# A change to a kernel

A Trainium2 kernel in Tile for eight cores. Each change is traced through the code before it is run; then its result is given, and at the end why.

## The inputs

From the reference program:

~~~python
kernel_name = 'mk_decoder_preln_d1_seqx_r4_ea51df'
~~~

The reference program's inputs, by name, type and shape, before any split over the cores:

~~~text
x: bfloat16 [4, 1024, 256]
ctx_1024: bfloat16 [4, 64, 256]
L0_attn_W_qkv: bfloat16 [256, 768]
L0_attn_b_qkv: bfloat16 [768]
L0_attn_W_out: bfloat16 [256, 256]
L0_attn_b_out: bfloat16 [256]
L0_xattn_Wq: bfloat16 [256, 256]
L0_xattn_bq: bfloat16 [256]
L0_xattn_Wk: bfloat16 [256, 256]
L0_xattn_bk: bfloat16 [256]
L0_xattn_Wv: bfloat16 [256, 256]
L0_xattn_bv: bfloat16 [256]
L0_xattn_Wo: bfloat16 [256, 256]
L0_xattn_bo: bfloat16 [256]
L0_ffn_W_fc: bfloat16 [1024, 256]
L0_ffn_ln_w: bfloat16 [1024]
L0_ffn_ln_b: bfloat16 [1024]
L0_ffn_W_proj: bfloat16 [256, 1024]
~~~

## The kernel

This version passes the check below.

~~~python
import numpy as np
import concourse.bass as bass
from concourse import mybir
F32 = mybir.dt.float32
BF16 = mybir.dt.bfloat16
ACTF = mybir.ActivationFunctionType
ALU = mybir.AluOpType
AXX = mybir.AxisListType.X
P = 128
E = 256
H = 16
D = 16
HID = 1024
LN_EPS = 1e-5
ALL8 = ("core_a", "core_b", "hbm")
def input_shard_spec():
    return {
        "x": (("core_a", "core_b"), "hbm", None),
        "ctx_1024": (("core_a", "core_b"), None, None),
        "L0_ffn_W_fc": (ALL8, None),
        "L0_ffn_W_proj": (None, ALL8),
        "L0_ffn_ln_w": (ALL8,),
        "L0_ffn_ln_b": (ALL8,),
    }
def peer(arm, src_rank, dst_rank):
    from concourse.libnrt import PhysicalAddress, get_dma_mask_from_physical, logical_to_physical_core_id
    base = arm.logical - arm.logical % 8
    src = logical_to_physical_core_id(base + src_rank, arm.node_id_4)
    dst = logical_to_physical_core_id(base + dst_rank, arm.node_id_4)
    pa = PhysicalAddress.from_phys(dst, node_id=arm.node_id_4)
    return pa.pnc, pa.rid, get_dma_mask_from_physical(src, dst)
def kernel(tc, ins, outs):
    from contextlib import ExitStack
    with ExitStack() as st:
        build(tc, ins, outs[0], st)
def build(tc, ins, out, st):
    nc = tc.nc
    V, A, T, G = nc.vector, nc.scalar, nc.tensor, nc.gpsimd
    cpool = st.enter_context(tc.tile_pool(name="const", bufs=1))
    wpool = st.enter_context(tc.tile_pool(name="work", bufs=2))
    ppool = st.enter_context(tc.tile_pool(name="probs", bufs=8))
    psS = st.enter_context(tc.tile_pool(name="psS", bufs=2, space=bass.MemoryType.PSUM))
    psO = st.enter_context(tc.tile_pool(name="psO", bufs=1, space=bass.MemoryType.PSUM))
    psM = st.enter_context(tc.tile_pool(name="psM", bufs=2, space=bass.MemoryType.PSUM))
    def misc(shape, dt=F32):
        return psM.tile(shape, dt, name="misc")
    def bigp(shape):
        return psS.tile(shape, F32, name="S")
    def const(shape, dt, name):
        return cpool.tile(shape, dt, name=name)
    A.preload_act_table_set("natural_log_exp_and_others")
    xv = ins["x"][0].rearrange("(p t) d -> p t d", t=4)
    xt = [const([P, n, E], BF16, f"xt{i}") for i, n in enumerate((1, 1, 2))]
    xs = [xt[0][:, 0, :], xt[1][:, 0, :], xt[2][:, 0, :], xt[2][:, 1, :]]
    hm = np.zeros((P, 140), np.float32)
    hm[:, :128] = np.eye(P)
    for p in range(P):
        hm[p, 128 + p // 16] = 1.0
        hm[p, 136 + p // 16 % 4] = 1.0
    import ml_dtypes
    cst_d = nc.inline_tensor(hm.astype(ml_dtypes.bfloat16), name="cst_d")
    cst = const([P, 140], BF16, "cst")
    ident = cst[:, 0:128]
    wq = ins["L0_attn_W_qkv"][:, :].rearrange("(k p) n -> p k n", p=P)
    wqkv = [const([P, 2, E], BF16, f"wqkv{i}") for i in range(3)]
    borow = const([1, E], BF16, "borow")
    nc.sync.dma_start(out=xt[0][:], in_=xv[:, 0:1, :])
    A.dma_start(out=wqkv[0][:], in_=wq[:, :, 0:256])
    nc.sync.dma_start(out=cst[:], in_=cst_d[:, :])
    bqc = const([P, 2], BF16, "bqc")
    A.dma_start(out=bqc[:], in_=ins["L0_attn_b_qkv"][0:256].rearrange("(c p) -> p c", p=P))
    nc.sync.dma_start(out=xt[1][:], in_=xv[:, 1:2, :])
    A.dma_start(out=wqkv[1][:], in_=wq[:, :, 256:512])
    nc.sync.dma_start(out=xt[2][:], in_=xv[:, 2:4, :])
    nc.sync.dma_start(out=wqkv[2][:], in_=wq[:, :, 512:768])
    epsc = const([P, 1], F32, "epsc")
    V.memset(epsc[:], LN_EPS)
    mhalf = const([P, 2], F32, "mhalf")
    ones_b = const([P, P], BF16, "ones_b")
    V.memset(ones_b[:], 1.0)
    ones_f = const([P, P], F32, "ones_f")
    scr = const([P, 512], BF16, "scr")
    V.memset(scr[:], 0.0)
    b2row = const([P, E], BF16, "b2row")
    bqf = const([P, 2], F32, "bqf")
    KV = [const([P, 2, 528], BF16, f"KV{g}") for g in range(4)]
    def Kap(t, c):
        return KV[t // 2][:, t % 2, c * P:(c + 1) * P]
    def Vap(t):
        return KV[t // 2][:, t % 2, 256:528].rearrange("p (h e) -> p h e", e=17)
    mask4 = const([P, 4, P], BF16, "mask4")
    mask8 = const([P, 8, P], BF16, "mask8")
    xnT = [const([P, 2, P], BF16, f"xnT{u}") for u in range(4)]
    Qm = [const([P, 2, 4, P], BF16, f"Qm{u}") for u in range(4)]
    QT = [const([P, 2, P], BF16, f"QT{u}") for u in range(4)]
    def rstd_pool(var, n, rs=None, eps=True):
        if rs is None:
            rs = wpool.tile([P, n], F32, name="ln_rs")
        if eps:
            ve = wpool.tile([P, n], F32, name="ln_ve")
            V.tensor_scalar(ve[:], var, LN_EPS, None, ALU.add)
            var = ve[:]
        G.tensor_tensor(rs[:], var, mhalf[:, :n], ALU.pow)
        return rs
    def stats(t, mv):
        bs = wpool.tile([P, 6], F32, name="u_bs")
        V.bn_stats(bs[:], xs[t])
        V.bn_aggr(mv, bs[:])
    def rstd_act(mv, n):
        lg = wpool.tile([P, n], F32, name="u_lg")
        A.activation(lg[:], mv, ACTF.Ln, bias=epsc[:])
        rs = wpool.tile([P, n], F32, name="u_rs")
        A.activation(rs[:], lg[:], ACTF.Exp, scale=-0.5)
        return rs
    def unit_norm(t, mean, rs):
        xn = wpool.tile([P, E], BF16, name="u_xn")
        V.tensor_scalar(xn[:], xs[t], mean, rs, ALU.subtract, ALU.mult)
        return xn
    def unit_T(t, xn):
        tp = misc([P, 2, P], BF16)
        for k in range(2):
            T.transpose(tp[:, k, :], xn[:, k * P:(k + 1) * P], ident)
        V.tensor_copy(xnT[t][:], tp[:])
    def unit_q(t, q):
        for c in range(2):
            for k in range(2):
                T.matmul(q[:, c * P:(c + 1) * P], lhsT=wqkv[0][:, k, c * P:(c + 1) * P], rhs=xnT[t][:, k, :],
                         start=(k == 0), stop=(k == 1))
    def unit_k(t, kk):
        for c in range(2):
            for k in range(2):
                T.matmul(kk[:, c * P:(c + 1) * P], lhsT=wqkv[1][:, k, c * P:(c + 1) * P], rhs=xnT[t][:, k, :],
                         start=(k == 0), stop=(k == 1))
    def unit_v(t):
        v = misc([P, E])
        for k in range(2):
            T.matmul(v[:], lhsT=xnT[t][:, k, :], rhs=wqkv[2][:, k, :], start=(k == 0), stop=(k == 1))
        V.tensor_copy(Vap(t)[:, :, 0:16], v[:].rearrange("p (h d) -> p h d", d=16))
    def qmask(u, c):
        V.tensor_tensor(Qm[u][:, c], QT[u][:, c, :].unsqueeze(1).to_broadcast([P, 4, P]), mask4[:], ALU.mult)
    def load_w(name):
        t = const([P, 2, E], BF16, "w_" + name)
        nc.sync.dma_start(out=t[:], in_=ins[name][:, :].rearrange("(k p) n -> p k n", p=P))
        return t
    fcs = const([P, E], BF16, "fcs")
    nc.sync.dma_start(out=fcs[:], in_=ins["L0_ffn_W_fc"][:, :])
    pjs = const([P, 2, P], BF16, "pjs")
    nc.sync.dma_start(out=pjs[:], in_=ins["L0_ffn_W_proj"][:, :].rearrange("(k p) h -> p k h", p=P))
    wout = load_w("L0_attn_W_out")
    ctxt = const([64, E], BF16, "ctxt")
    nc.sync.dma_start(out=ctxt[:], in_=ins["ctx_1024"][0])
    wk2 = load_w("L0_xattn_Wk")
    wq2 = load_w("L0_xattn_Wq")
    wv2 = load_w("L0_xattn_Wv")
    wo2 = load_w("L0_xattn_Wo")
    cols = const([P, 6], BF16, "cols")
    lnwb = const([P, 2], BF16, "lnwb")
    G.dma_start(out=cols[:, 0:2], in_=ins["L0_attn_b_qkv"][512:768].rearrange("(c p) -> p c", p=P))
    boutb = const([P, E], BF16, "boutb")
    G.dma_start(out=boutb[:], in_=ins["L0_attn_b_out"][:].unsqueeze(0).to_broadcast([P, E]))
    G.dma_start(out=lnwb[:, 0:1], in_=ins["L0_ffn_ln_w"][:].unsqueeze(1))
    G.dma_start(out=lnwb[:, 1:2], in_=ins["L0_ffn_ln_b"][:].unsqueeze(1))
    def late_loads():
        G.dma_start(out=cols[:, 2:4], in_=ins["L0_xattn_bv"][:].rearrange("(c p) -> p c", p=P))
        G.dma_start(out=cols[:, 4:6], in_=ins["L0_xattn_bq"][:].rearrange("(c p) -> p c", p=P))
        G.dma_start(out=borow[:], in_=ins["L0_xattn_bo"][:].unsqueeze(0))
    W = {}
    def transpose_w(src, name):
        dst = const([P, 2, E], BF16, name)
        tp = misc([P, 2, E], BF16)
        for o in range(2):
            for k in range(2):
                T.transpose(tp[:, k, o * P:(o + 1) * P], src[:, o, k * P:(k + 1) * P], ident)
        V.tensor_copy(dst[:], tp[:])
        return dst
    def prep_x():
        lr = const([P, 2, P], BF16, "lr")
        sc = const([P, 2], F32, "bsc")
        V.tensor_scalar(sc[:], cols[:, 0:2], 1.0 / 16.0, None, ALU.mult)
        for k in range(2):
            V.tensor_scalar(lr[:, k, :], ones_b[:], sc[:, k:k + 1], None, ALU.mult)
        yield 0, .5, 2
        bp = misc([P, E])
        for k in range(2):
            T.matmul(bp[:], lhsT=lr[:, k, :], rhs=wout[:, k, :], start=(k == 0), stop=(k == 1))
        b1 = const([P, E], F32, "b1")
        V.tensor_tensor(b1[:], bp[:], boutb[:], ALU.add)
        W["b1"] = b1
        yield .26, .33, 1
        ctxT = const([P, 2, 2, 64], BF16, "ctxT")
        ctp = misc([P, 2, 64], BF16)
        for k in range(2):
            T.transpose(ctp[:, k, :], ctxt[:, k * P:(k + 1) * P], cst[0:64, 0:64])
        V.tensor_copy(ctxT[:], ctp[:].unsqueeze(2).to_broadcast([P, 2, 2, 64]))
        yield .25, .2, 1
        wkT = transpose_w(wk2, "wkT")
        yield .26, .33, 1
        K2m = const([P, 2, 8, 64], BF16, "K2m")
        k2 = misc([P, 2, 64])
        for c in range(2):
            for k in range(2):
                T.matmul(k2[:, c, :], lhsT=wkT[:, k, c * P:(c + 1) * P], rhs=ctxT[:, k, 0, :],
                         start=(k == 0), stop=(k == 1))
        k2s = const([P, 2, 64], BF16, "k2s")
        V.tensor_copy(k2s[:], k2[:])
        yield .16, .15, 1
        for c in range(2):
            V.tensor_tensor(K2m[:, c], k2s[:, c, :].unsqueeze(1).to_broadcast([P, 8, 64]),
                            mask8[:, :, 0:64], ALU.mult)
            yield 0, .34, 1
        W["wqT"] = transpose_w(wq2, "wqT")
        W["bq2"] = const([P, 2], F32, "bq2f")
        V.tensor_copy(W["bq2"][:], cols[:, 4:6])
        W["K2m"] = K2m
        yield .26, .4, 1
        wvT = transpose_w(wv2, "wvT")
        yield .26, .33, 1
        v2 = misc([P, E])
        for k in range(2):
            T.matmul(v2[:], lhsT=ctxT[:, k, :, :], rhs=wvT[:, k, :], start=(k == 0), stop=(k == 1))
        v2v = v2[:].rearrange("p (pr two d) -> p pr two d", two=2, d=16)
        for i in range(2):
            hs = slice(64 * i, 64 * i + 64)
            V.tensor_copy(V2x[hs, :, i, 0:16], v2v[hs, :, i, :])
        W["V2ok"] = 1
        yield .26, .4, 1
        W["woT"] = transpose_w(wo2, "woT")
        yield .26, .33, 1
        bp = misc([1, E])
        for k in range(2):
            T.matmul(bp[:], lhsT=cols[:, 2 + k:3 + k], rhs=W["woT"][:, k, :], start=(k == 0), stop=(k == 1))
        V.tensor_tensor(b2row[0:1, :], bp[:], borow[:], ALU.add)
        W["b2"] = b2row
        yield .35, .33, 1
    V2x = const([P, 8, 2, 17], BF16, "V2x")
    xb = const([P, 4, E], BF16, "xb")
    asum = const([P, 2], F32, "asum")
    gall = const([P, 8, 2], F32, "gall")
    wsh = const([P, 770], BF16, "wsh")
    wts = const([P, 8, 770], BF16, "wts")
    lnwf = const([P, 2], F32, "lnwf")
    def prep_pool():
        G.memset(V2x[:], 0.0)
        for i in range(2):
            G.memset(V2x[64 * i:64 * i + 64, :, i, 16:17], 1.0)
        G.memset(wsh[:, 512:513], 1.0)
        G.memset(wsh[:, 513:514], -1.0)
        G.tensor_copy(lnwf[:], lnwb[:])
        yield 0, 0, 1
        while "b1" not in W:
            yield 0, 0, 1
        for t in range(4):
            G.tensor_tensor(xb[:, t, :], xs[t], W["b1"][:], ALU.add)
            yield 0, 0, 1
        W["xb"] = 1
    def prep_f(cc):
        V.tensor_reduce(asum[:, 0:1], fcs[:], AXX, ALU.add, apply_absolute_value=True)
        V.tensor_reduce(asum[:, 1:2], pjs[:].rearrange("p a b -> p (a b)"), AXX, ALU.add, apply_absolute_value=True)
        cc.remote_dma_broadcast_einops(gall[:].rearrange("p r w -> p r w"), asum[:], remote_sem=cc.sems[2],
                                       repeat="R p f -> S p R f")
        cc.wait_inc(cc.sems[2], 16, acquire=[gall[:]])
        yield 0, .7, 14
        gsum = const([P, 2], F32, "gsum")
        V.tensor_reduce(gsum[:], gall[:].rearrange("p r w -> p w r"), AXX, ALU.add)
        yield 0, .1, 1
        gm = misc([P, 2])
        T.matmul(gm[:], lhsT=ones_f[:], rhs=gsum[:], start=True, stop=True)
        thr = const([P, 2, 2], F32, "thr")
        V.tensor_scalar(thr[:, :, 0], gm[:], 1.0 / (HID * E), 1e-6, ALU.mult, ALU.add)
        V.tensor_scalar(thr[:, :, 1], thr[:, :, 0], -0.5, None, ALU.mult)
        V.tensor_scalar(thr[:, :, 0], thr[:, :, 0], 0.5, None, ALU.mult)
        yield .1, .4, 1
        tern = []
        for wi, w in enumerate((fcs[:], pjs[:].rearrange("p a b -> p (a b)"))):
            ta = const([P, E], BF16, f"ta{wi}")
            tb = const([P, E], BF16, f"tb{wi}")
            V.tensor_scalar(ta[:], w, thr[:, wi, 1:2], 1.0, ALU.is_ge, ALU.subtract)
            V.tensor_scalar(tb[:], w, thr[:, wi, 0:1], None, ALU.is_gt)
            V.tensor_tensor(tb[:], tb[:], ta[:], ALU.add)
            tern.append(tb)
            yield 0, .6, 2
        tp = misc([P, 2, 2, P], BF16)
        for wi in range(2):
            for k in range(2):
                T.transpose(tp[:, wi, k, :], tern[wi][:, k * P:(k + 1) * P], ident)
        V.tensor_copy(wsh[:, 0:256], tp[:, 0])
        wp0 = const([P, E], BF16, "wp0")
        V.tensor_copy(wp0[:], tp[:, 1])
        yield .26, .4, 1
        G.tensor_scalar(wsh[:, 256:512], wp0[:], lnwf[:, 0:1], None, ALU.mult)
        G.tensor_scalar(wsh[:, 514:770], wp0[:], lnwf[:, 1:2], None, ALU.mult)
        cc.remote_dma_broadcast_einops(wts[:], wsh[:], remote_sem=cc.sems[3], repeat="R p f -> S p R f")
        cc.wait_inc(cc.sems[3], 16, acquire=[wts[:]])
        yield 0, 0, 9
        wsum = const([P, 4, 512], F32, "wsum")
        for t in range(4):
            for k, o in ((0, 256), (1, 514)):
                G.tensor_tensor(wsum[:, t, k * E:(k + 1) * E], wts[:, 2 * t, o:o + 256], wts[:, 2 * t + 1, o:o + 256],
                                ALU.add)
                yield 0, 0, 1
        for a, c in ((0, 1), (2, 3), (0, 2)):
            for k in range(2):
                ks = slice(k * E, (k + 1) * E)
                G.tensor_tensor(wsum[:, a, ks], wsum[:, a, ks], wsum[:, c, ks], ALU.add)
                yield 0, 0, 1
        W["wsum"] = wsum
        yield 0, 0, 1
        for k in range(2):
            col_sum(k)
            yield .5, .35, 2
        for b in range(2):
            add_c0(b)
            yield 0, 0, 1
    def col_sum(k):
        for nm in ("c0", "cs")[k:k + 1]:
            cs = misc([P, E])
            T.matmul(cs[:], lhsT=ones_f[:], rhs=W["wsum"][:, 0, (1 - k) * E:(2 - k) * E], start=True, stop=True)
            W[nm] = const([P, E], F32, nm + "f")
            V.tensor_copy(W[nm][:], cs[:])
    rall = const([P, 8, H], F32, "rall")
    cnt = const([P, 2], F32, "cnt")
    def normalise(O, idx=None):
        Ov = O[:, 0:272].rearrange("p (h e) -> p h e", e=17)
        if idx is None:
            r = wpool.tile([P, H], F32, name="rl")[:]
        else:
            r = rall[:, idx, :]
        V.reciprocal(r, Ov[:, :, 16])
        ao = wpool.tile([P, E], BF16, name="ao")
        V.tensor_tensor(ao[:].rearrange("p (h d) -> p h d", d=16), Ov[:, :, 0:16],
                        r.unsqueeze(2).to_broadcast([P, H, D]), ALU.mult)
        return ao
    def o_sum(b):
        o = wpool.tile([P, 272], F32, name="osum")
        V.tensor_copy(o[:], Ob[b][1][:, 0:272])
        yield
        V.tensor_tensor(o[:], o[:], Ob[b][0][:, 0:272], ALU.add)
        yield o
    def count_safe(j, idxs):
        n = len(idxs) * H
        r = rall[:, idxs[0]:idxs[-1] + 1, :].rearrange("p a h -> p (a h)")
        ok = wpool.tile([P, n], F32, name=f"ok{j}")
        V.tensor_scalar(ok[:], r, 1e-22, None, ALU.is_ge)
        ok2 = wpool.tile([P, n], F32, name=f"okb{j}")
        V.scalar_tensor_tensor(ok2[:], r, 1e22, ok[:], ALU.is_le, ALU.mult, accum_out=cnt[:, j:j + 1])
    def safe_flag(tile):
        cm = tile[:, 130:131]
        for j in range(2):
            T.matmul(cm, lhsT=ones_f[:], rhs=cnt[:, j:j + 1], start=(j == 0), stop=(j == 1),
                     skip_group_check=True)
        V.tensor_scalar(flag[:], cm[0:1, :], P * 8 * H - 0.5, None, ALU.is_gt)
    flag = const([1, 1], mybir.dt.int32, "flag")
    def safe_transpose(p):
        tp = misc([P, 8, P], BF16)
        for i in range(8):
            T.transpose(tp[:, i, :], p[:, i * P:(i + 1) * P], ident)
        pT = wpool.tile([P, 8, P], BF16, name="pT")
        V.tensor_copy(pT[:], tp[:])
        return pT
    def recompute():
        ds = bass.ds
        qall = const([P, 8, P], BF16, "qall")
        qw = const([P, 16, P], BF16, "qw")
        osb = const([P, 16, 17], F32, "osb")
        xall = const([P, 4, E], F32, "xall")
        gall2 = const([P, 4, 8 * P], BF16, "gall2")
        xcall = const([P, 4, E], F32, "xcall")
        yall = const([P, 4, E], BF16, "yall")
        for u in range(4):
            V.tensor_copy(qall[:, 2 * u:2 * u + 2, :], QT[u][:])
        with tc.For_i(0, 4) as b:
            for c in range(2):
                for g in range(2):
                    V.tensor_tensor(qw[:, c * 8 + g * 4:c * 8 + g * 4 + 4, :],
                                    qall[:, ds(b * 2 + c, 1), :].to_broadcast([P, 4, P]),
                                    mask8[:, g * 4:g * 4 + 4, :], ALU.mult)
            with tc.For_i(0, 16) as h:
                S = bigp([P, 8 * P])
                for kb in range(8):
                    T.matmul(S[:, kb * P:(kb + 1) * P], lhsT=qw[:, ds(h, 1), :].rearrange("p a q -> p (a q)"),
                             rhs=KV[kb // 2][:, kb % 2, ds((h // 8) * P, P)], start=True, stop=True)
                m = wpool.tile([P, 1], F32, name="rmax")
                V.tensor_reduce(m[:], S[:], AXX, ALU.max)
                V.tensor_scalar(m[:], m[:], -1.0, None, ALU.mult)
                p = wpool.tile([P, 8 * P], BF16, name="psafe")
                A.activation(p[:], S[:], ACTF.Exp, bias=m[:])
                pT = safe_transpose(p)
                o = misc([P, 17])
                for kb in range(8):
                    T.matmul(o[:], lhsT=pT[:, kb, :], rhs=KV[kb // 2][:, kb % 2, ds(h * 17 + 256, 17)],
                             start=(kb == 0), stop=(kb == 7))
                V.tensor_copy(osb[:, ds(h, 1), :].rearrange("p a e -> p (a e)"), o[:])
            aoT = transpose_act(normalise(osb[:].rearrange("p h e -> p (h e)")), "aoT", False)
            X = misc([P, E])
            T.matmul(X[:], lhsT=ident, rhs=xb[:, ds(b, 1), :].rearrange("p a e -> p (a e)"), start=True, stop=False,
                     skip_group_check=True)
            for k in range(2):
                T.matmul(X[:], lhsT=aoT[:, k, :], rhs=wout[:, k, :], start=False, stop=(k == 1), skip_group_check=True)
            mv, rs = ln_stats(X[:])
            q2T = x_q(transpose_act(ln_norm(X[:], mv, rs), "xn2T", False))
            S = bigp([P, 2, 512])
            for c in range(2):
                T.matmul(S[:, c, :], lhsT=q2T[:, c, :], rhs=W["K2m"][:, c].rearrange("p h m -> p (h m)"),
                         start=True, stop=True)
            Sv = S[:].rearrange("p c (h m) -> p (c h) m", m=64)
            m = wpool.tile([P, H], F32, name="xmax")
            V.tensor_reduce(m[:], Sv, AXX, ALU.max)
            sh = wpool.tile([P, H, 64], F32, name="xshift")
            V.tensor_tensor(sh[:], Sv, m[:].unsqueeze(2).to_broadcast([P, H, 64]), ALU.subtract)
            p = wpool.tile([P, 8 * P], BF16, name="psafe")
            A.activation(p[:], sh[:].rearrange("p h m -> p (h m)"), ACTF.Exp, scale=0.25)
            pT = safe_transpose(p)
            O2 = misc([P, 512])
            for pr in range(8):
                T.matmul(O2[:, pr * 34:(pr + 1) * 34], lhsT=pT[:, pr, :], rhs=V2x[:, pr, :, :],
                         start=(pr == 0), stop=True, skip_group_check=True)
            x_proj(X, transpose_act(normalise(O2), "ao2T", False))
            xv = xall[:, ds(b, 1), :].rearrange("p a e -> p (a e)")
            V.tensor_copy(xv, X[:])
            mv, rs = ln_stats(xv)
            xT = transpose_act(ln_norm(xv, mv, rs), "xn3s", False)
            xc = xcall[:, ds(b, 1), :].rearrange("p a e -> p (a e)")
            V.tensor_tensor(xc, xv, W["c0"][:], ALU.add)
            S = bigp([P, 8, P])
            for t in range(8):
                for k in range(2):
                    T.matmul(S[:, t, :], lhsT=wts[:, t, k * P:(k + 1) * P], rhs=xT[:, k, :],
                             start=(k == 0), stop=(k == 1))
            gs = wpool.tile([P, 8, P], BF16, name="gs")
            A.activation(gs[:].rearrange("p t q -> p (t q)"), S[:].rearrange("p t q -> p (t q)"), ACTF.Gelu)
            V.tensor_copy(gall2[:, ds(b, 1), :].rearrange("p a e -> p (a e)"), gs[:].rearrange("p t q -> p (t q)"))
            Gt["safe"] = gs
            y_stat("safe")
            y_main("safe")
            sm, rs = y_rs("safe")
            V.scalar_tensor_tensor(yall[:, ds(b, 1), :].rearrange("p a e -> p (a e)"), y_mid("safe", sm)[:], rs[:], xc,
                                   ALU.mult, ALU.add)
        for i in range(3):
            V.tensor_copy(Gt[i][:].rearrange("p t q -> p (t q)"), gall2[:, i, :])
            V.tensor_copy(x2c[i][:], xcall[:, i, :])
        V.tensor_copy(yout[0][:], yall[:, 0, :])
        return xall[:, 3, :]
    def evac(dst, src, tail):
        if tail:
            A.activation(dst, src, ACTF.Copy)
        else:
            V.tensor_copy(dst, src)
    def transpose_pe(src):
        tp = misc([P, 2, P], BF16)
        for k in range(2):
            T.transpose(tp[:, k, :], src[:, k * P:(k + 1) * P], ident)
        return tp
    def transpose_act(src, name, tail):
        tp = misc([P, 2, P], BF16)
        for k in range(2):
            T.transpose(tp[:, k, :], src[:, k * P:(k + 1) * P], ident)
        dst = wpool.tile([P, 2, P], BF16, name=name)
        evac(dst[:], tp[:], tail)
        return dst
    def ln_stats(src, mv=None, rs=None):
        bs = wpool.tile([P, 6], F32, name="c_bs")
        if mv is None:
            mv = wpool.tile([P, 2], F32, name="c_mv")
        V.bn_stats(bs[:], src)
        V.bn_aggr(mv[:], bs[:])
        return mv, rstd_pool(mv[:, 1:2], 1, rs)
    def ln_norm(src, mv, rs):
        xn = wpool.tile([P, E], BF16, name="c_xn")
        V.tensor_scalar(xn[:], src, mv[:, 0:1], rs[:], ALU.subtract, ALU.mult)
        return xn
    xn3T = [const([P, 2, P], BF16, f"xn3T{b}") for b in range(4)]
    x2c = [const([P, E], F32, f"x2c{b}") for b in range(4)]
    yout = [const([P, E], BF16, f"yout{b}") for b in range(4)]
    def chain(b):
        ao = normalise([*o_sum(b)][1], b)
        yield 0, 2.0, 1
        aoT = transpose_act(ao, "aoT", False)
        yield .13, .2, 1
        while "xb" not in W:
            yield 0, 0, 1
        pr = misc([P, E])
        for k in range(2):
            T.matmul(pr[:], lhsT=aoT[:, k, :], rhs=wout[:, k, :], start=(k == 0), stop=(k == 1))
        V.tensor_tensor(x2c[b][:], pr[:], xb[:, b, :], ALU.add)
        mv, rs = ln_stats(x2c[b][:])
        yield .26, .85, 2
        xn = ln_norm(x2c[b][:], mv, rs)
        yield 0, .45, 2 if b < 2 else 1
        xn2T = transpose_act(xn, "xn2T", False)
        yield .13, .2, 1
        while "K2m" not in W:
            yield 0, 0, 1
        q2T = x_q(xn2T)
        yield .26, .4, 1
        for hf in range(2):
            x_S(b, hf, q2T)
            if hf or b < 2:
                yield .26, 0, 1
        pts = [x_exp(b, hf) for hf in range(2)]
        yield -.4, 0, 1
        while "V2ok" not in W:
            yield 0, 0, 1
        for hf in range(2):
            x_PV(b, hf, pts[hf])
        yield .2, 0, 1
        ao2 = normalise(W["O2", b], 4 + b)
        yield 0, .6, 1
        ao2T = transpose_act(ao2, "ao2T", False)
        yield .13, .2, 1
        while "b2" not in W:
            yield 0, 0, 1
        pr = misc([P, E])
        T.matmul(pr[:], lhsT=ones_b[:], rhs=W["b2"][:], start=True, stop=False)
        for k in range(2):
            T.matmul(pr[:], lhsT=ao2T[:, k, :], rhs=W["woT"][:, k, :], start=False, stop=(k == 1))
        V.tensor_tensor(x2c[b][:], pr[:], x2c[b][:], ALU.add)
        mv, rs = ln_stats(x2c[b][:])
        yield .4, .85, 2 if b < 2 else 1
        xn3 = ln_norm(x2c[b][:], mv, rs)
        yield 0, .45, 2 if b < 2 else 1
        tp = misc([P, 2, P], BF16)
        for k in range(2):
            T.transpose(tp[:, k, :], xn3[:, k * P:(k + 1) * P], ident)
        V.tensor_copy(xn3T[b][:], tp[:])
        yield .13, .2, 1
    def x_proj(X, ao2T):
        T.matmul(X[:], lhsT=ones_b[:], rhs=W["b2"][:], start=False, stop=False, skip_group_check=True)
        for k in range(2):
            T.matmul(X[:], lhsT=ao2T[:, k, :], rhs=W["woT"][:, k, :], start=False, stop=(k == 1),
                     skip_group_check=True)
    def add_c0(b):
        G.tensor_tensor(x2c[b][:], x2c[b][:], W["c0"][:], ALU.add)
    def tail_chain(rest, osum3):
        b = 3
        ao = normalise(next(osum3), b)
        gelu(0)
        hidden(1, range(0, 3))
        aoT = transpose_act(ao, "aoT", False)
        rest(1)
        hidden(1, range(3, 8))
        gelu(1)
        X = psO.tile([P, 512], F32, name="O0")[:, 0:E]
        T.matmul(X[:], lhsT=ident, rhs=xb[:, b, :], start=True, stop=False, skip_group_check=True)
        for k in range(2):
            T.matmul(X[:], lhsT=aoT[:, k, :], rhs=wout[:, k, :], start=False, stop=(k == 1), skip_group_check=True)
        mv, rs = ln_stats(X[:])
        yM[0] = psO.tile([P, 512], F32, name="O1")[:]
        y_stat(0)
        sm0 = wpool.tile([P, 3], F32, name="sm")
        var0 = y_var(0, sm0)
        y_stat(1)
        keep_warm(yM[0], 22, 48)
        xn = ln_norm(X[:], mv, rs)
        rs0 = rstd_pool(var0[:], 1, eps=False)
        rest(1)
        y_main(0, range(0, 4))
        xn2T = transpose_act(xn, "xn2T", False)
        y_main(0, range(4, 7))
        var1 = y_var(1, sm1)
        q2T = x_q(xn2T)
        rest(99)
        add_c0(2)
        y_main(0, range(7, 8))
        S = bigp([P, 8, P])
        for hf in range(2):
            Stile["x", b, hf] = S[:, 4 * hf:4 * hf + 4, :]
        x_S(b, 0, q2T)
        x_S(b, 1, q2T)
        pt0 = x_exp(b, 0)
        pt1 = x_exp(b, 1)
        rstd_pool(var1[:], 1, rs1, eps=False)
        y_fin(0, y_mid(0, sm0), rs0)
        hidden(2)
        x_PV(b, 0, pt0)
        x_PV(b, 1, pt1)
        gelu(2)
        count_safe(0, range(0, 7))
        y_main(1)
        ao2 = normalise(W["O2", b], 7)
        count_safe(1, [7])
        tp = transpose_pe(ao2)
        ao2T = wpool.tile([P, 2, P], BF16, name="ao2T")
        V.tensor_copy(ao2T[:], tp[:])
        safe_flag(misc([P, 256]))
        x_proj(X, ao2T)
        keep_warm(bigp([P, 512]), 2, 256)
        y_mid(1, sm1, tt1)
        y_main(2)
        ln_stats(X[:], mv3, rs3)
        safe = nc.values_load(flag[:], min_val=0, max_val=1)
        with tc.If(safe, preferred_fallthrough_block=False) as guard:
            pass
        with guard.Else():
            V.tensor_copy(X[:], recompute())
            ln_stats(X[:], mv3, rs3)
            y_stat(1)
            y_rs(1, sm1, rs1)
            yM[1] = bigp([P, 512])
            y_main(1)
            y_mid(1, sm1, tt1)
            y_main(2)
        y_stat(2)
        xn3 = ln_norm(X[:], mv3, rs3)
        tp = transpose_pe(xn3)
        V.tensor_copy(xn3T[b][:], tp[:])
        pieces = (range(0, 2), range(2, 5), range(5, 8))
        yS[3] = [misc([P, 2, P]), bigp([P, 8, P]), bigp([P, 8, P])]
        Gt[3] = const([P, 8, P], BF16, "G3")
        for S, ts in zip(yS[3], pieces):
            for t in ts:
                for k in range(2):
                    T.matmul(S[:, t - ts[0], :], lhsT=wts[:, t, k * P:(k + 1) * P], rhs=xn3T[3][:, k, :],
                             start=(k == 0), stop=(k == 1))
        for S, ts in zip(yS[3], pieces):
            A.activation(Gt[3][:, ts[0]:ts[-1] + 1, :], S[:, 0:len(ts), :], ACTF.Gelu)
        y_fin(1, tt1, rs1)
        send([0], 4)
        send([1], 5)
        sm2, rs2 = y_rs(2)
        tt2 = y_mid(2, sm2)
        V.tensor_tensor(x2c[b][:], X[:], W["c0"][:], ALU.add)
        y_fin(2, tt2, rs2)
        send([2], 6)
        y_stat(3, range(0, 5))
        y_main(3, range(0, 1))
        y_stat(3, range(5, 8))
        y_main(3, range(1, 8))
        sm3, rs3b = y_rs(3)
        y_fin(3, y_mid(3, sm3), rs3b)
        send([3], 7)
    def x_q(xn2T):
        q2 = misc([P, 2, P])
        q2T = wpool.tile([P, 2, P], BF16, name="q2T")
        for c in range(2):
            for k in range(2):
                T.matmul(q2[:, c, :], lhsT=W["wqT"][:, k, c * P:(c + 1) * P], rhs=xn2T[:, k, :],
                         start=(k == 0), stop=(k == 1))
        V.tensor_tensor(q2T[:], q2[:], W["bq2"][:].unsqueeze(2).to_broadcast([P, 2, P]), ALU.add)
        return q2T
    def x_S(b, hf, q2T):
        if ("x", b, hf) not in Stile:
            Stile["x", b, hf] = misc([P, 4, P])[:]
        S = Stile["x", b, hf]
        for g in range(4):
            T.matmul(S[:, g, :], lhsT=W["K2m"][:, hf, 2 * g:2 * g + 2, :].rearrange("p h m -> p (h m)"),
                     rhs=q2T[:, hf, :], start=True, stop=True)
    def x_exp(b, hf):
        pt = wpool.tile([P, 4, P], BF16, name="pt2")
        A.activation(pt[:], Stile.pop(("x", b, hf)), ACTF.Exp, scale=0.25)
        return pt
    def x_PV(b, hf, pt):
        if hf == 0:
            W["O2t", b] = misc([P, 512])
        O2 = W["O2t", b]
        for j in range(4):
            pr = hf * 4 + j
            T.matmul(O2[:, pr * 34:(pr + 1) * 34], lhsT=pt[:, j, :], rhs=V2x[:, pr, :, :],
                     start=(pr == 0), stop=True, skip_group_check=True)
        if hf == 1:
            W["O2", b] = O2
    Gt, yS, yP, yM = {}, {}, {}, {}
    mv3, rs3, sm1, rs1, tt1 = (const([P, n], F32, nm) for n, nm in
                               ((2, "mv3"), (1, "rs3"), (3, "sm1"), (1, "rs1"), (E, "tt1")))
    def hidden(b, ts=range(8)):
        if (b, ts[0] // 4) not in yS:
            yS[b, ts[0] // 4] = S = bigp([P, 8, P])
            if len(ts) != 4:
                yS[b, 1] = S
        S = yS[b, ts[0] // 4]
        for t in ts:
            for k in range(2):
                T.matmul(S[:, t, :], lhsT=wts[:, t, k * P:(k + 1) * P], rhs=xn3T[b][:, k, :],
                         start=(k == 0), stop=(k == 1))
    def gelu(b):
        if b not in Gt:
            Gt[b] = const([P, 8, P], BF16, f"G{b}")
        g = Gt[b]
        for hf in range(2):
            hs = slice(hf * 4, hf * 4 + 4)
            A.activation(g[:, hs, :], yS[b, hf][:, hs, :], ACTF.Gelu)
    def y_stat(b, ts=range(8)):
        if ts[0] == 0:
            yP[b] = misc([P, 512])
        y = yP[b]
        g = Gt[b]
        for t in ts:
            T.matmul(y[:, 0:128], lhsT=g[:, t, :], rhs=g[:, t, :], start=(t == 0), stop=(t == 7),
                     skip_group_check=True)
            T.matmul(y[:, 128:130], lhsT=g[:, t, :], rhs=wts[:, t, 512:514], start=False, stop=(t == 7),
                     skip_group_check=True)
    def y_main(b, ts=range(8)):
        if b not in yM:
            yM[b] = bigp([P, 2, 512])[:, 0, :] if b == "safe" else psO.tile([P, 512], F32, name="O1")[:]
        g = Gt[b]
        for t in ts:
            T.matmul(yM[b][:, 0:256], lhsT=g[:, t, :], rhs=wts[:, t, 256:512], start=(t == 0), stop=(t == 7),
                     skip_group_check=True)
    def y_var(b, sm):
        y = yP[b]
        dg = wpool.tile([P, P], F32, name="dg")
        V.tensor_scalar(sm[:, 0:2], y[:, 128:130], 1.0 / HID, None, ALU.mult)
        V.scalar_tensor_tensor(dg[:], y[:, 0:128], 1.0 / HID, ident, ALU.mult, ALU.mult, accum_out=sm[:, 2:3])
        nm = wpool.tile([P, 1], F32, name="nm")
        V.tensor_scalar(nm[:], sm[:, 0:1], sm[:, 1:2], LN_EPS, ALU.mult, ALU.add)
        var = wpool.tile([P, 1], F32, name="var")
        V.tensor_tensor(var[:], nm[:], sm[:, 2:3], ALU.add)
        return var
    def y_rs(b, sm=None, rs=None):
        if sm is None:
            sm = wpool.tile([P, 3], F32, name="sm")
        return sm, rstd_pool(y_var(b, sm)[:], 1, rs, eps=False)
    def y_mid(b, sm, tt=None):
        if tt is None:
            tt = wpool.tile([P, E], F32, name="tt")
        V.scalar_tensor_tensor(tt[:], W["cs"][:], sm[:, 1:2], yM[b][:, 0:256], ALU.mult, ALU.add)
        return tt
    def y_fin(b, tt, rs):
        V.scalar_tensor_tensor(yout[b][:], tt[:], rs[:], x2c[b][:], ALU.mult, ALU.add)
    every = [const([P, 7, E], BF16, f"every{b}") for b in range(4)]
    ov = out[:, :, :].flatten_outer_dims().rearrange("(r p t) d -> p r t d", r=8, t=4)
    def send(blocks, sem):
        cc = W["cc"]
        for arm in tc.SwitchCoreId([mybir.EngineType.Pool, mybir.EngineType.SP], n=128):
            r = arm.logical % 8
            if r == 0:
                for b in blocks:
                    nc.sync.dma_start(out=ov[:, 0, b, :], in_=yout[b][:])
                n = len(blocks) * sum(bin(peer(arm, s, 0)[2]).count("1") for s in range(1, 8))
                cc.wait_inc(cc.sems[sem], n, acquire=[every[b][:] for b in blocks])
                for b in blocks:
                    nc.sync.dma_start(out=ov[:, 1:8, b, :], in_=every[b][:])
            else:
                pid, rid, mask = peer(arm, r, 0)
                for b in blocks:
                    cc.remote_dma(every[b][:, r - 1, :], yout[b][:], remote_sem=cc.sems[sem],
                                  pid=pid, routing_id=rid, dma_engine_mask=mask)
    tiles = [(b, kb, c) for b in range(4) for kb in range(8) for c in range(2)]
    Stile = {}
    Ob = {}
    def emit_S(i, fill=0):
        b, kb, c = tiles[i]
        S = bigp([P, 2, 512])
        for g in range(2 if fill else 0):
            rows = slice(64 * g, 64 * g + 64)
            T.matmul(S[:, g, 0:fill], lhsT=Kap(kb, c)[rows], rhs=scr[rows, 0:fill], start=True, stop=True)
        for g in range(2):
            rows = slice(64 * g, 64 * g + 64)
            T.matmul(S[:, g, :], lhsT=Kap(kb, c)[rows], rhs=Qm[b][rows, c].rearrange("p h q -> p (h q)"),
                     start=True, stop=True)
        Stile[i] = S
    def emit_exp(i):
        pt = ppool.tile([P, 8, P], BF16, name="pt")
        A.activation(pt[:].rearrange("p h q -> p (h q)"), Stile.pop(i)[:].rearrange("p g n -> p (g n)"), ACTF.Exp)
        return pt
    def emit_PV(i, pt):
        b, kb, c = tiles[i]
        if b not in Ob:
            Ob[b] = [psO.tile([P, 512], F32, name=f"O{g}") for g in range(2)]
        first, last = i % 16 == 0, i % 16 >= 14
        for j in range(8):
            h = c * 8 + j
            for g in range(2 if i < 62 else 1):
                rows = slice(64 * g, 64 * g + 64) if i < 62 else slice(0, P)
                T.matmul(Ob[b][g][:, h * 17:h * 17 + 17], lhsT=pt[rows, j, :], rhs=Vap(kb)[rows, h, :],
                         start=(first and j == 0), stop=last, skip_group_check=True)
    class Lane:
        def __init__(self, gen, start=0, force=False, urgent=False):
            self.gen, self.ready, self.force, self.urgent, self.live = gen, start, force, urgent, True
        def step(self):
            try:
                c = next(self.gen)
                return c
            except StopIteration:
                self.live = False
                return None
    class Side:
        def __init__(self):
            self.lanes, self.pe, self.dve, self.spent = [], 0.5, 1.0, 0
        def pump(self, i):
            self.pe = min(self.pe + .4, .45)
            self.spent = 0
            self.dve = min(self.dve + 0.85, 1.0)
            for l in self.lanes:
                while l.live and l.ready <= i and (l.force or l.urgent and i >= 46 or (self.pe > 0 and self.dve > 0)):
                    c = l.step()
                    if c is not None:
                        self.pe -= c[0]
                        self.spent += max(c[0], 0)
                        self.dve -= c[1]
                        l.ready = i + c[2]
            self.lanes = [l for l in self.lanes if l.live]
        def drain(self, n):
            while self.lanes and n > 0:
                n -= 1
                self.lanes[0].step()
                self.lanes = [l for l in self.lanes if l.live]
    def qmasks(u):
        for c in range(2):
            qmask(u, c)
            yield 0, .34, 1
    def qpart(t):
        q = misc([P, E])
        unit_q(t, q)
        for c in range(2):
            V.tensor_scalar(QT[t][:, c, :], q[:, c * P:(c + 1) * P], bqf[:, c:c + 1], None, ALU.add)
    def kpart(t):
        kk = misc([P, E])
        unit_k(t, kk)
        V.tensor_copy(KV[t // 2][:, t % 2, 0:256], kk[:])
    def keep_warm(out, n, width):
        for _ in range(n):
            T.matmul(out[:, 0:width], lhsT=scr[:, 0:P], rhs=scr[:, 0:width], start=True, stop=True)
    def startup():
        wu = bigp([P, 2, 512])
        keep_warm(wu[:, 0, :], 74, 48)
        G.tensor_copy(mask4[:], cst[:, 136:140].unsqueeze(2).to_broadcast([P, 4, P]))
        for g in range(2):
            G.memset(KV[g][:, :, 256:528].rearrange("p s (h e) -> p s h e", e=17)[:, :, :, 16:17], 16.0)
        G.memset(mhalf[:], -0.5)
        G.memset(ones_f[:], 1.0)
        G.memset(b2row[:], 0.0)
        G.tensor_copy(mask8[:], cst[:, 128:136].unsqueeze(2).to_broadcast([P, 8, P]))
        mv = const([P, 4, 2], F32, "mv")
        stats(0, mv[:, 0, :])
        rs0 = rstd_act(mv[:, 0, 1:2], 1)
        V.tensor_copy(bqf[:], bqc[:])
        xn0 = unit_norm(0, mv[:, 0, 0:1], rs0[:])
        stats(1, mv[:, 1, :])
        rs1 = rstd_act(mv[:, 1, 1:2], 1)
        unit_T(0, xn0)
        q = misc([P, E])
        unit_q(0, q)
        for c in range(2):
            A.activation(QT[0][:, c, :], q[:, c * P:(c + 1) * P], ACTF.Identity, bias=bqf[:, c:c + 1])
        kk = misc([P, E])
        unit_k(0, kk)
        stats(2, mv[:, 2, :])
        stats(3, mv[:, 3, :])
        A.activation(KV[0][:, 0, 0:256], kk[:], ACTF.Copy)
        rs = rstd_act(mv[:, 2:4, 1], 2)
        qmask(0, 0)
        keep_warm(wu[:, 1, :], 28, 48)
        xn1 = unit_norm(1, mv[:, 1, 0:1], rs1[:])
        emit_S(0)
        qmask(0, 1)
        unit_T(1, xn1)
        kk = misc([P, E])
        unit_k(1, kk)
        emit_S(1)
        xn2 = unit_norm(2, mv[:, 2, 0:1], rs[:, 0:1])
        V.tensor_copy(KV[0][:, 1, 0:256], kk[:])
        xn3 = unit_norm(3, mv[:, 3, 0:1], rs[:, 1:2])
        unit_T(2, xn2)
        return xn3
    def units(cc, xn3):
        unit_v(0)
        kpart(2)
        yield .52, .66, 1
        unit_T(3, xn3)
        unit_v(1)
        pair_send(cc, 0)
        yield .4, .5, 1
        kpart(3)
        yield .26, .33, 1
        unit_v(2)
        yield .26, .33, 1
        unit_v(3)
        pair_send(cc, 1)
        late_loads()
        yield .26, .33, 1
    def qlane(u):
        qpart(u)
        yield .26, .5, 1
        yield from qmasks(u)
    def pair_send(cc, g):
        for arm in tc.SwitchCoreId([ENG.Pool], n=128):
            r = arm.logical % 8
            pid, rid, mask = peer(arm, r, r ^ 1)
            cc.remote_dma(KV[2 + g][:].rearrange("p s n -> p (s n)"), KV[g][:].rearrange("p s n -> p (s n)"),
                          remote_sem=cc.sems[g], pid=pid, routing_id=rid, dma_engine_mask=mask)
            cc.wait_inc(cc.sems[g], bin(peer(arm, r ^ 1, r)[2]).count("1"), acquire=[KV[2 + g][:]])
    ENG = mybir.EngineType
    shared = [KV[2], KV[3], gall, wts] + every
    with tc.collective(replica_groups=[list(range(8))], shared_outs=[e[:] for e in shared], sems=8) as cc:
        with tc.manual_schedule(engines={ENG.PE, ENG.Activation, ENG.DVE, ENG.Pool}):
            side = Side()
            W["cc"] = cc
            un = Lane(units(cc, startup()), 0, True)
            pf = Lane(prep_f(cc), 9)
            side.lanes = [un, Lane(prep_pool(), 6, True), Lane(qlane(1), 5, True), Lane(qlane(2), 20),
                          Lane(qlane(3), 36), Lane(prep_x(), 6), pf]
            pvq = []
            def pv():
                i, pt = pvq.pop(0)
                emit_PV(i, pt)
                if i % 16 == 15 and i < 63:
                    l = Lane(chain(i // 16), i + (5 if i < 47 else 4), urgent=i == 47)
                    side.dve -= l.step()[1]
                    side.lanes.insert(len(side.lanes) - (1 if side.lanes and side.lanes[-1].gen is pf.gen else 0), l)
            for i in range(64):
                pvq.append((i, emit_exp(i)))
                if i + 2 < 64:
                    emit_S(i + 2, max(0, min(512, int(450 - 1800 * side.spent)) // 32 * 32))
                if i % 16 == 0 and i > 0:
                    pv()
                elif i % 16 >= 2 or i < 16 and i > 0:
                    for _ in range(2 if len(pvq) > 2 else 1):
                        pv()
                if i < 62:
                    side.pump(i)
                elif i == 62:
                    while len(pvq) > 1:
                        pv()
                    osum3 = o_sum(3)
                    next(osum3)
                    hidden(0, range(0, 2))
            while len(pvq) > 1:
                pv()
            hidden(0, range(2, 4))
            pv()
            hidden(0, range(4, 8))
            tail_chain(side.drain, osum3)
~~~

## The check

Each version is built for the chip and then run in the instruction-level simulator with its race detector on. The run must end, and the outputs must be finite and agree with the reference within bounds. A version can fail by a data race, a semaphore race, a deadlock, NaN or inf, wrong values, a read of memory that it has not written, or a refusal by the build. The simulator fills memory that was never written with NaN and refuses most reads of bytes that still belong to an earlier tile. Tile gives a tile its slot at its first write; tiles of one tag take their slots in the order in which the code first writes them, while other ready work may be reordered; a deadlock over slots is found when the kernel is built.

## Change 1, to the kernel above

~~~diff
--- before.py
+++ after.py
@@ -97,9 +97,8 @@
         if rs is None:
             rs = wpool.tile([P, n], F32, name="ln_rs")
         if eps:
-            ve = wpool.tile([P, n], F32, name="ln_ve")
-            V.tensor_scalar(ve[:], var, LN_EPS, None, ALU.add)
-            var = ve[:]
+            G.tensor_scalar(rs[:], var, LN_EPS, -0.5, ALU.add, ALU.pow)
+            return rs
         G.tensor_tensor(rs[:], var, mhalf[:, :n], ALU.pow)
         return rs
     def stats(t, mv):
~~~

### Trace

1. The diff has one hunk, in `rstd_pool`.
 - Removed from the `eps` branch: the `ln_ve` work tile, the DVE add of `LN_EPS`, and the rebinding `var = ve[:]`.
 - Added: `G.tensor_scalar(rs[:], var, LN_EPS, -0.5, ALU.add, ALU.pow)` and an early return.
 - Touched: tags `ln_ve` (gone) and `ln_rs`, the `mv`, `rs3` and `mv3` tiles, and `mhalf` (fewer readers). No semaphore index and no PSUM tag is named.

2. Which calls take the new line? `ln_stats` ends in `rstd_pool(mv[:, 1:2], 1, rs)`, with `eps` at its default True. The calls `rstd_pool(var0[:], 1, eps=False)`, `rstd_pool(var1[:], 1, rs1, eps=False)` and the one in `y_rs` pass False and still reach `G.tensor_tensor(rs[:], var, mhalf[:, :n], ALU.pow)`. Startup uses `rstd_act`, which is untouched. `mhalf` therefore still has readers and its memset stays needed.

3. Could the GpSimd operand be in PSUM? The skill page on PSUM says GpSimd cannot touch it, and `ln_stats(X[:], mv3, rs3)` has a PSUM source. That source goes only to `V.bn_stats(bs[:], src)`. The Pool instruction reads `mv[:, 1:2]`, where `mv` is `wpool.tile([P, 2], F32, name="c_mv")` or the const `mv3`, both in SBUF. Its output is `ln_rs` or `rs3`, SBUF as well. Memory legality closes.

4. Shape and dtype: input `[128,1]` F32, output `[128,1]` F32, two fp32 immediates. The input starts 4 bytes into the row, which is a multiple of the element size. `ALU.pow` is already run on Pool by the tensor_tensor form, and the two-scalar tensor_scalar form is used with add and mult on DVE. Pool runs tensor_scalar with one pointer scalar in `G.tensor_scalar(wsh[:, 256:512], wp0[:], lnwf[:, 0:1], None, ALU.mult)`. The exact pair add then pow on Pool appears nowhere else, and the Trainium skill does not say which ALU ops that form admits. No printed line refuses it, and a small doubt stays.

5. Arithmetic: the argument order matches `V.tensor_scalar(thr[:, :, 0], gm[:], 1.0 / (HID * E), 1e-6, ALU.mult, ALU.add)`, so op0 takes the first scalar. The result is (var + 1e-5) to the power -0.5. For var = 0.25 that is about 2.0, as before. For var = 0 it is about 316, finite. Swapping the ops would give var^-0.5 first, but add is listed first. The result differs at most by rounding.

6. Who writes the new read? `V.bn_aggr(mv[:], bs[:])` on DVE fills both columns immediately before the call. The former order was bn_aggr, DVE add, Pool pow; the new edge is DVE bn_aggr to Pool. Tile tracks the access to `mv` and generates that wait. No explicit wait went with the removed line.

7. Does reuse of `c_mv` (bufs=2) change? In chain 0 the first aggregate fills slot 0, Pool reads it, then `ln_norm` reads `mv[:, 0:1]` and `rs[:]`. The second aggregate fills slot 1; the third reuses slot 0 after both readers. With chains interleaved, a third writer on DVE could come before the `ln_norm` of the first holder. Would that be a new deadlock? That slot already waited for the same `ln_norm` on DVE. The added Pool reader precedes that `ln_norm`, since it produces its `rs`, so the release is no later in dependency order.

8. Could the Pool queue now block? The Pool instruction stands at the same place in Pool order as the former pow. It waits on bn_aggr, which is earlier in DVE order than the former add. Calls such as `cc.wait_inc(cc.sems[3], 16, acquire=[wts[:]])` and the Pool instructions that read `wts` keep their positions, so no new cycle forms. Dropping `ln_ve` only removes slot waits.

9. The guarded path: `ln_stats(X[:], mv3, rs3)` runs before `tc.If` and again in `guard.Else()`. The second bn_aggr rewrites `mv3` after Pool read it, a write-after-read across engines. It is a tracked tile dependency, of the same kind as rs3 being read on DVE and rewritten on Pool. Inside `For_i`, the back edge is a full barrier by default.

10. GpSimd ordering between cores: the Pool instruction reads and writes the same partitions, so each core handles its own 16. Its input comes from DVE with a wait. Sharing the port with DVE costs time only.

11. Weighing: no fault follows from the traced lines. The riskiest new access is Pool's read of `mv[:, 1:2]`, closed by `V.bn_aggr(mv[:], bs[:])` with Tile's tracked edge and by `mv` being in SBUF. The residual risk is a build refusal of add/pow in Pool's tensor_scalar. The forecast is a pass.

Verdict before the run: it passes the check (chance of passing: 83 in 100).

### Result

The version was refused by the build.

~~~text
AssertionError: tensor_scalar on nc.gpsimd: op0=add and op1=pow must each be one of bypass, add, subtract, mult, max, min, is_equal, is_gt, is_ge, is_le, is_lt, the Pool engine's TENSOR_SCALAR op set (neuron-cc: NCC_IXCG966 "Instruction engine check failed (Pool)"; a bit-vector op pair is a Vector-engine-only form there, NCC_IBIR766). not_equal and the bit-vector ops run on nc.vector.tensor_scalar; divide, pow, mod and abs_max on neither engine's tensor_scalar
~~~

## Trying a fix

The build refuses `G.tensor_scalar(rs[:], var, LN_EPS, -0.5, ALU.add, ALU.pow)`, the line that the change put into `rstd_pool`. The message gives the ops that Pool's tensor_scalar admits: op0=add is among them, op1=pow is not, and pow is on neither engine's tensor_scalar. Step 4 left this as a small doubt, because Pool ran pow before only through tensor_tensor. The repair has to keep the add of `LN_EPS` on Pool without the `ln_ve` tile, and take the power by an admitted form. A one-op add into `rs` followed by the existing `G.tensor_tensor` with `mhalf` does both. Moving the add back to DVE would undo the change. The two other `G.tensor_scalar` lines, in `prep_f`, use only mult and need no repair.

~~~diff
--- before.py
+++ after.py
@@ -98,6 +98,6 @@
             rs = wpool.tile([P, n], F32, name="ln_rs")
         if eps:
-            G.tensor_scalar(rs[:], var, LN_EPS, -0.5, ALU.add, ALU.pow)
-            return rs
+            G.tensor_scalar(rs[:], var, LN_EPS, None, ALU.add)
+            var = rs[:]
         G.tensor_tensor(rs[:], var, mhalf[:, :n], ALU.pow)
         return rs
~~~

Pool's tensor_scalar now has add alone, and pow goes through the tensor_tensor form that passed before. The new risk is the in-place power on `rs`: both instructions cover the same partitions, so each core reads only its own result, and Tile tracks the dependency. The `wsum` sums already run in place on Pool. No tile or semaphore is added, and `mhalf` is filled in `startup`. The result is still (var + 1e-5) to the power -0.5, so a pass is likely. Chance of passing: 94 in 100.

The patched version passed the check.

The run confirms that add alone on Pool's `tensor_scalar`, followed by the in-place `tensor_tensor` pow, builds and gives correct values in the simulator; the patched version was not run on a chip. The patch cures the fault. `ln_ve` and the DVE add stay removed. What it gives up is the single fused Pool instruction: the `eps` path now issues two. The code shows no other place to mend.

## Why change 1 failed

Each ALU op of an instruction has to be in the set that this instruction admits on its engine. The set comes from the build's message, and data, order and slots play no part in it. Before the change, Pool's `tensor_scalar` lines used only mult, the add of `LN_EPS` ran on DVE, and the power went through a different instruction.

On a chip. The build refuses this version, so no program exists and nothing reaches a chip.

The trace in hindsight. Step 4 went wrong. It noted that the add and pow pair on Pool "appears nowhere else", yet ended with "No printed line refuses it, and a small doubt stays", which lets the absence of a refusal stand in for evidence. It counted `ALU.pow` in Pool's `tensor_tensor` in favour of `tensor_scalar`, though these are different instructions.

The printed code held a hint: `rstd_pool` used a whole constant tile, `mhalf`, filled with -0.5, just to raise to a constant power. A `tensor_scalar` pow with an immediate would make that tile pointless. This suggests the restriction without proving it; the op list itself is only in the message.

Step 11 named the refusal as the residual risk, but the forecast gave it too little weight. Step 5's arithmetic describes an instruction that was never built. Step 9's comparison with `rs3` is also wrong, though it decides nothing: DVE first reads `rs3` in `ln_norm(X[:], mv3, rs3)`, after the guarded block, so its second write follows only an earlier write on Pool. The patched version reaches the same formula in two instructions and passes.

To carry over. When a change puts an op into a `tensor_scalar` or moves one to another engine, check each of op0 and op1 against the set that this instruction admits on that engine, since the same op in the engine's `tensor_tensor` proves nothing. A passing kernel that feeds a constant from a memset tile instead of an immediate is a hint that the immediate form may be refused.
